# A change to a kernel

A Trainium2 kernel in Tile for eight cores. Each change is traced through the code before it is run; then its result is given, and at the end why.

## The reference

~~~python
import numpy as np
import jax
import jax.numpy as jnp
def _softmax(x, axis=-1):
    return jax.nn.softmax(x, axis=axis)
def _gelu(x):
    return jax.nn.gelu(x, approximate=True)
def _silu(x):
    return jax.nn.silu(x)
def _sigmoid(x):
    return jax.nn.sigmoid(x)
def _layernorm(x, axis=-1, eps=1e-05):
    m = jnp.mean(x, axis=axis, keepdims=True)
    v = jnp.var(x, axis=axis, keepdims=True)
    return (x - m) / jnp.sqrt(v + eps)
def _scatter_add(tgt, idx, src, axis=0):
    return tgt.at[idx].add(src)
def _segment_sum(src, seg, n):
    return jax.ops.segment_sum(src, seg, n)
kernel_name = 'mk_seq_preln_d1_jaxref_r4_5ad24f'
def setup_float32(seed: int=0):
    np.random.seed(seed)
    _w = jnp.asarray
    def _L0_attn_setup():
        import jax, jax.numpy as jnp
        import numpy as np
        EMB = 256
        HEADS = 16
        key = jax.random.key(0)
        ks = jax.random.split(key, 6)
        s = 1.0 / np.sqrt(EMB)
        x = jax.random.normal(ks[0], (2, 512, EMB), dtype=jnp.float32)
        Wk = jax.random.normal(ks[1], (EMB, EMB), dtype=jnp.float32) * s
        Wq = jax.random.normal(ks[2], (EMB, EMB), dtype=jnp.float32) * s
        Wv = jax.random.normal(ks[3], (EMB, EMB), dtype=jnp.float32) * s
        Wo = jax.random.normal(ks[4], (EMB, EMB), dtype=jnp.float32) * s
        bo = jax.random.normal(ks[5], (EMB,), dtype=jnp.float32) * s
        return {'x': x, 'Wk': Wk, 'Wq': Wq, 'Wv': Wv, 'Wo': Wo, 'bo': bo}
    _L0_attn_in = _L0_attn_setup()
    def _L0_ffn_setup():
        import jax, jax.numpy as jnp
        import numpy as np
        B, T, D = (4, 512, 256)
        H, DH, E, SEL = (8, 64, 5, 2)
        def _topk_mask(logits, k):
            _, idx = jax.lax.top_k(logits, k)
            return jnp.sum(jax.nn.one_hot(idx, logits.shape[-1], dtype=logits.dtype), axis=-2)
        key = jax.random.key(0)
        ks = jax.random.split(key, 7)
        s = 0.02
        x = jax.random.normal(ks[0], (B, T, D), dtype=jnp.float32)
        Wq = jax.random.normal(ks[1], (D, H * DH), dtype=jnp.float32) * s
        Wk = jax.random.normal(ks[2], (D, H * DH), dtype=jnp.float32) * s
        Ws = jax.random.normal(ks[3], (D, H * E), dtype=jnp.float32) * s
        Wd = jax.random.normal(ks[4], (D, H * E), dtype=jnp.float32) * s
        Wv = jax.random.normal(ks[5], (E, D, DH), dtype=jnp.float32) * s
        Wo = jax.random.normal(ks[6], (E, DH, D), dtype=jnp.float32) * s
        return {'x': x, 'Wq': Wq, 'Wk': Wk, 'Ws': Ws, 'Wd': Wd, 'Wv': Wv, 'Wo': Wo}
    _L0_ffn_in = _L0_ffn_setup()
    _d = {'L0_attn_x': _L0_attn_in['x'], 'L0_attn_Wk': _L0_attn_in['Wk'], 'L0_attn_Wq': _L0_attn_in['Wq'], 'L0_attn_Wv': _L0_attn_in['Wv'], 'L0_attn_Wo': _L0_attn_in['Wo'], 'L0_attn_bo': _L0_attn_in['bo'], 'L0_ffn_Wq': _L0_ffn_in['Wq'], 'L0_ffn_Wk': _L0_ffn_in['Wk'], 'L0_ffn_Ws': _L0_ffn_in['Ws'], 'L0_ffn_Wd': _L0_ffn_in['Wd'], 'L0_ffn_Wv': _L0_ffn_in['Wv'], 'L0_ffn_Wo': _L0_ffn_in['Wo']}
    _x0 = _d['L0_attn_x']
    _d['L0_attn_x'] = jax.random.normal(jax.random.fold_in(jax.random.key(0), 1), (32, 512, 256), dtype=_x0.dtype)
    del _x0
    return _d
def reference_float32(L0_attn_x, L0_attn_Wk, L0_attn_Wq, L0_attn_Wv, L0_attn_Wo, L0_attn_bo, L0_ffn_Wq, L0_ffn_Wk, L0_ffn_Ws, L0_ffn_Wd, L0_ffn_Wv, L0_ffn_Wo):
    def _L0_attn_ref(x, Wk, Wq, Wv, Wo, bo):
        import jax, jax.numpy as jnp
        import numpy as np
        EMB = 256
        HEADS = 16
        b, seq, emb = x.shape
        h = HEADS
        hd = emb // h
        k = (x @ Wk.T).reshape(b, seq, h, hd).transpose(0, 2, 1, 3)
        q = (x @ Wq.T).reshape(b, seq, h, hd).transpose(0, 2, 1, 3)
        v = (x @ Wv.T).reshape(b, seq, h, hd).transpose(0, 2, 1, 3)
        scores = jnp.einsum('bhqd,bhkd->bhqk', q, k) / jnp.sqrt(jnp.float32(emb))
        attn = jax.nn.softmax(scores, axis=-1)
        out = jnp.einsum('bhqk,bhkd->bhqd', attn, v)
        out = out.transpose(0, 2, 1, 3).reshape(b, seq, emb)
        return out @ Wo.T + bo
    def _L0_ffn_ref(x, Wq, Wk, Ws, Wd, Wv, Wo):
        import jax, jax.numpy as jnp
        import numpy as np
        B, T, D = (4, 512, 256)
        H, DH, E, SEL = (8, 64, 5, 2)
        def _topk_mask(logits, k):
            _, idx = jax.lax.top_k(logits, k)
            return jnp.sum(jax.nn.one_hot(idx, logits.shape[-1], dtype=logits.dtype), axis=-2)
        e, d, dh = Wv.shape
        h = Wq.shape[1] // dh
        b, t, _ = x.shape
        scale = dh ** (-0.5)
        q = (x @ Wq).reshape(b, t, h, dh).transpose(0, 2, 1, 3)
        k = (x @ Wk).reshape(b, t, h, dh).transpose(0, 2, 1, 3)
        gl_v = (x @ Ws).reshape(b, t, h, e)
        wv = _topk_mask(gl_v, SEL) * jax.nn.sigmoid(gl_v)
        xv = jnp.einsum('btd,edk->btek', x, Wv)
        v = jnp.einsum('bthe,btek->bhtk', wv, xv)
        scores = jnp.einsum('bhid,bhjd->bhij', q * scale, k)
        probs = jax.nn.softmax(scores, axis=-1)
        attn = jnp.einsum('bhij,bhjd->bihd', probs, v)
        gl_o = (x @ Wd).reshape(b, t, h, e)
        mask_o = _topk_mask(gl_o, SEL)
        out = jnp.einsum('bthe,bthk,ekd->btd', mask_o, attn, Wo)
        return out
    x = L0_attn_x
    x = x + _L0_attn_ref(_layernorm(x, axis=-1), L0_attn_Wk, L0_attn_Wq, L0_attn_Wv, L0_attn_Wo, L0_attn_bo)
    x = x + _L0_ffn_ref(_layernorm(x, axis=-1), L0_ffn_Wq, L0_ffn_Wk, L0_ffn_Ws, L0_ffn_Wd, L0_ffn_Wv, L0_ffn_Wo)
    return x
_drawn_inputs = setup_float32
def setup_float32(seed=0):
    import zlib
    import numpy as np
    out = dict(_drawn_inputs(seed))
    spreads = {}
    factors = {'L0_attn_Wk': 2.908,
     'L0_attn_Wq': 2.859,
     'L0_ffn_Wq': 8.0,
     'L0_ffn_Wk': 8.0,
     'L0_ffn_Ws': 6.204,
     'L0_ffn_Wd': 5.668,
     'L0_ffn_Wv': 2.857,
     'L0_ffn_Wo': 2.765}
    for name, (base, spread) in spreads.items():
        noise = np.random.default_rng([zlib.crc32(name.encode()), seed]).standard_normal(out[name].shape)
        drawn = base * np.exp(spread * noise) if base else spread * noise
        out[name] = jnp.asarray(drawn.astype(out[name].dtype))
    for name, factor in factors.items():
        out[name] = (out[name] * factor).astype(out[name].dtype)
    return out
def setup_inputs():
    return {k: jnp.asarray(v).astype(jnp.bfloat16) for k, v in setup_float32(0).items()}
def reference(**inputs):
    out = reference_float32(**{k: v.astype(jnp.float32) for k, v in inputs.items()})
    return jax.tree.map(lambda v: v.astype(jnp.bfloat16), out)
~~~

## The kernel

This version passes the check below.

~~~python
import concourse.tile as tile
import concourse.bass as bass
from concourse import mybir
from concourse.masks import make_identity
dt = mybir.dt
A = mybir.AluOpType
F = mybir.ActivationFunctionType
AX = mybir.AxisListType
BF = dt.bfloat16
FP = dt.float32
HF = dt.float16
NB = 4
def input_shard_spec():
    return {"L0_attn_x": (("core_a", "core_b", "hbm"), None, None)}
def kernel(tc, ins, outs):
    nc = tc.nc
    x = ins["L0_attn_x"]
    out = outs[0]
    eps_ln = 1e-5
    from contextlib import ExitStack
    with ExitStack() as es:
        cst = es.enter_context(tc.sbuf_pool(name="cst", bufs=1))
        b2 = es.enter_context(tc.sbuf_pool(name="b2", bufs=2))
        b3 = es.enter_context(tc.sbuf_pool(name="b3", bufs=3))
        pp = es.enter_context(tc.sbuf_pool(name="pp", bufs=6))
        psS = es.enter_context(tc.psum_pool(name="psS", bufs=3))
        psM = es.enter_context(tc.psum_pool(name="psM", bufs=2))
        xt = [cst.tile([128, 4, 256], BF, name=f"x{b}") for b in range(NB)]
        for b in range(1):
            nc.sync.dma_start(out=xt[b][:], in_=x[b].rearrange("(p t) d -> p t d", t=4))
        ident = cst.tile([128, 128], BF, name="ident")
        make_identity(nc, ident[:])
        identh = cst.tile([128, 128], HF, name="identh")
        nc.vector.tensor_copy(identh[:], ident[:])
        wnat = {}
        for i, n in enumerate(["Wk", "Wq", "Wv", "Wo"]):
            wnat[n] = cst.tile([128, 2, 256], BF, name=f"nat{n}")
            eng = nc.scalar if i % 2 == 0 else nc.sync
            eng.dma_start(out=wnat[n][:], in_=ins["L0_attn_" + n][:].rearrange("(c p) i -> p c i", p=128))
        for b in range(1, NB):
            nc.sync.dma_start(out=xt[b][:], in_=x[b].rearrange("(p t) d -> p t d", t=4))
        bo = cst.tile([128, 256], BF, name="bo")
        nc.gpsimd.memset(bo[:], 0.0)
        nc.sync.dma_start(out=bo[0:1, :], in_=ins["L0_attn_bo"][:].unsqueeze(0))
        ones0 = cst.tile([128, 128], BF, name="ones0")
        nc.gpsimd.memset(ones0[:], 0.0)
        nc.gpsimd.memset(ones0[0:1, :], 1.0)
        wq2 = cst.tile([128, 2, 512], BF, name="wq2")
        nc.sync.dma_start(out=wq2[:], in_=ins["L0_ffn_Wq"][:].rearrange("(c p) n -> p c n", p=128))
        wk2 = cst.tile([128, 2, 512], BF, name="wk2")
        nc.sync.dma_start(out=wk2[:], in_=ins["L0_ffn_Wk"][:].rearrange("(c p) n -> p c n", p=128))
        wvg = cst.tile([128, 2, 400], BF, name="wvg")
        for c in range(2):
            nc.sync.dma_start(out=wvg[:, c, 0:320].rearrange("p (e k) -> p e k", e=5),
                              in_=ins["L0_ffn_Wv"][:, 128 * c:128 * c + 128, :].rearrange("e p k -> p e k"))
        nc.sync.dma_start(out=wvg[:, :, 320:360], in_=ins["L0_ffn_Ws"][:].rearrange("(c p) n -> p c n", p=128))
        nc.sync.dma_start(out=wvg[:, :, 360:400], in_=ins["L0_ffn_Wd"][:].rearrange("(c p) n -> p c n", p=128))
        wo2 = cst.tile([128, 3, 256], BF, name="wo2")
        nc.gpsimd.memset(wo2[:, 2, :], 0.0)
        wo2f = ins["L0_ffn_Wo"][:].rearrange("e k d -> (e k) d")
        nc.sync.dma_start(out=wo2[:, 0:2, :], in_=wo2f[0:256, :].rearrange("(c p) d -> p c d", p=128))
        nc.sync.dma_start(out=wo2[0:64, 2, :], in_=wo2f[256:320, :])
        mhalf = cst.tile([128, 4], FP, name="mhalf")
        nc.gpsimd.memset(mhalf[:], -0.5)
        V1 = [cst.tile([128, 4, 16, 18], HF, name=f"V1_{i}") for i in range(2)]
        V2 = [cst.tile([128, 4, 8, 66], HF, name=f"V2_{i}") for i in range(2)]
        U = [cst.tile([128, 4, 384], HF, name=f"U_{i}") for i in range(2)]
        for i in range(2):
            nc.gpsimd.memset(V1[i][:], 1.0)
            nc.gpsimd.memset(V2[i][:], 1.0)
            nc.gpsimd.memset(U[i][:], 0.0)
        R1 = cst.tile([128, NB, 64], FP, name="R1")
        R2 = cst.tile([128, NB, 32], FP, name="R2")
        wT = {}
        for n in ["Wk", "Wq", "Wv", "Wo"]:
            tp = psM.tile([128, 2, 256], BF, name="m")
            for c in range(2):
                for k in range(2):
                    nc.tensor.transpose(tp[:, k, 128 * c:128 * c + 128], wnat[n][:, c, 128 * k:128 * k + 128], ident[:])
            if n == "Wk":
                for par in range(2):
                    t = cst.tile([128, 2, 256], BF, name=f"wTk{par}")
                    nc.vector.memset(t[:], 0.0)
                    v = lambda a: a.rearrange("p c (s two d) -> p (c s) two d", two=2, d=16)[:, :, par, :]
                    nc.vector.tensor_copy(v(t[:]), v(tp[:]))
                    wT[f"Wk{par}"] = t
            else:
                t = cst.tile([128, 2, 256], BF, name=f"wT{n}")
                nc.vector.tensor_copy(t[:], tp[:])
                wT[n] = t
        st = [dict() for _ in range(NB)]
        def layernorm_T(src, b, which):
            bs = b3.tile([128, 4, 6], FP, name="bs")
            mv = b3.tile([128, 4, 2], FP, name="mv")
            for t in range(4):
                nc.vector.bn_stats(bs[:, t, :], src[:, t, :])
                nc.vector.bn_aggr(mv[:, t, :], bs[:, t, :])
            ve = b3.tile([128, 4], FP, name="ve")
            nc.vector.tensor_scalar(ve[:], mv[:, :, 1], eps_ln, None, A.add)
            rs = b3.tile([128, 4], FP, name="rs")
            nc.gpsimd.tensor_tensor(rs[:], ve[:], mhalf[:], A.pow)
            nm = b3.tile([128, 4], FP, name="nm")
            nc.vector.scalar_tensor_tensor(nm[:], mv[:, :, 0], -1.0, rs[:], A.mult, A.mult)
            xn = b2.tile([128, 4, 256], HF, name="xn")
            for t in range(4):
                nc.gpsimd.tensor_scalar(xn[:, t, :], src[:, t, :], rs[:, t:t + 1], nm[:, t:t + 1], A.mult, A.add)
            tp = psM.tile([128, 2, 512], HF, name="m")
            for k in range(2):
                for t in range(4):
                    nc.tensor.transpose(tp[:, k, 128 * t:128 * t + 128], xn[:, t, 128 * k:128 * k + 128], identh[:])
            xT = b2.tile([128, 2, 512], HF, name=f"xT{which}")
            nc.vector.tensor_copy(xT[:], tp[:])
            return xT
        def prep1(b):
            xT = layernorm_T(xt[b], b, 1)
            qT = b2.tile([128, 2, 512], HF, name="q1T")
            kT = b2.tile([128, 2, 2, 512], HF, name="k1T")
            for c in range(2):
                for par in range(2):
                    ps = psM.tile([128, 512], FP, name="m")
                    for k in range(2):
                        nc.tensor.matmul(ps[:], wT[f"Wk{par}"][:, k, 128 * c:128 * c + 128], xT[:, k, :], start=(k == 0), stop=(k == 1))
                    nc.vector.tensor_copy(kT[:, c, par, :], ps[:])
                ps = psM.tile([128, 512], FP, name="m")
                for k in range(2):
                    nc.tensor.matmul(ps[:], wT["Wq"][:, k, 128 * c:128 * c + 128], xT[:, k, :], start=(k == 0), stop=(k == 1))
                nc.vector.tensor_copy(qT[:, c, :], ps[:])
            for tpair in range(2):
                ps = psM.tile([128, 2, 256], FP, name="m")
                for j in range(2):
                    t = 2 * tpair + j
                    for k in range(2):
                        nc.tensor.matmul(ps[:, j, :], xT[:, k, 128 * t:128 * t + 128], wT["Wv"][:, k, :], start=(k == 0), stop=(k == 1))
                nc.vector.tensor_copy(V1[b % 2][:, 2 * tpair:2 * tpair + 2, :, 0:16], ps[:].rearrange("p t (h d) -> p t h d", d=16))
            st[b].update(q1=qT, k1=kT)
        def attn1(b):
            qT, kT = st[b]["q1"], st[b]["k1"]
            O1 = b2.tile([128, 4, 256], HF, name="O1")
            for c in range(2):
                for par in range(2):
                    acc = None
                    for qt in range(4):
                        S = [psS.tile([128, 2, 4, 128], FP, name="S") for _ in range(2)]
                        for kt in range(4):
                            for s in range(4):
                                nc.tensor.matmul(S[s // 2][:, s % 2, kt, :], kT[32 * s:32 * s + 32, c, par, 128 * kt:128 * kt + 128],
                                                 qT[32 * s:32 * s + 32, c, 128 * qt:128 * qt + 128], start=True, stop=True)
                        P = []
                        for i in range(2):
                            p = pp.tile([128, 2, 4, 128], BF, name="P")
                            nc.scalar.activation(p[:], S[i][:], F.Exp, scale=1.0 / 16.0)
                            P.append(p)
                        if qt % 2 == 0:
                            acc = psM.tile([128, 2, 4, 17], FP, name="m")
                        for s in range(4):
                            h = 8 * c + 2 * s + par
                            for kt in range(4):
                                nc.tensor.matmul(acc[:, qt % 2, s, :], P[s // 2][:, s % 2, kt, :], V1[b % 2][:, kt, h, 0:17],
                                                 start=(kt == 0), stop=(kt == 3))
                        if qt % 2 == 1:
                            o = ((c * 2 + par) * 2 + qt // 2) * 8
                            r = R1[:, b, o:o + 8].rearrange("p (t s) -> p t s", t=2)
                            nc.vector.reciprocal(r, acc[:, :, :, 16])
                            dst = O1[:, qt - 1:qt + 1, 128 * c:128 * c + 128].rearrange("p t (s two d) -> p t s two d", two=2, d=16)[:, :, :, par, :]
                            nc.vector.tensor_tensor(dst, acc[:, :, :, 0:16], r.unsqueeze(3).broadcast_to([128, 2, 4, 16]), A.mult)
            st[b]["O1"] = O1
        def mid(b):
            O1 = st[b]["O1"]
            tp = psM.tile([128, 2, 512], HF, name="m")
            for k in range(2):
                for t in range(4):
                    nc.tensor.transpose(tp[:, k, 128 * t:128 * t + 128], O1[:, t, 128 * k:128 * k + 128], identh[:])
            oT = b2.tile([128, 2, 512], HF, name="oT")
            nc.vector.tensor_copy(oT[:], tp[:])
            x2 = b3.tile([128, 4, 256], FP, name="x2")
            for tpair in range(2):
                ps = psM.tile([128, 2, 256], FP, name="m")
                for j in range(2):
                    t = 2 * tpair + j
                    for k in range(2):
                        nc.tensor.matmul(ps[:, j, :], oT[:, k, 128 * t:128 * t + 128], wT["Wo"][:, k, :], start=(k == 0), stop=False)
                    nc.tensor.matmul(ps[:, j, :], ones0[:], bo[:], start=False, stop=True)
                nc.vector.tensor_tensor(x2[:, 2 * tpair:2 * tpair + 2, :], ps[:], xt[b][:, 2 * tpair:2 * tpair + 2, :], A.add)
            st[b]["x2"] = x2
            xT = layernorm_T(x2, b, 2)
            xv = b2.tile([128, 4, 320], HF, name="xv")
            gl = b2.tile([128, 4, 16, 5], FP, name="gl")
            for t in range(4):
                ps = psM.tile([128, 400], FP, name="m")
                for k in range(2):
                    nc.tensor.matmul(ps[:], xT[:, k, 128 * t:128 * t + 128], wvg[:, k, :], start=(k == 0), stop=(k == 1))
                nc.vector.tensor_scalar(xv[:, t, :], ps[:, 0:320], 0.5, None, A.mult)
                nc.vector.tensor_copy(gl[:, t, :, :], ps[:, 320:400].rearrange("p (g e) -> p g e", e=5))
            glf = gl[:].rearrange("p t g e -> p (t g) e")
            th = b2.tile([128, 4, 40], FP, name="th")
            nc.scalar.activation(th[:], gl[:, :, 0:8, :], F.Tanh, scale=0.5)
            m1 = b2.tile([128, 64], FP, name="m1")
            nc.vector.tensor_reduce(m1[:], glf, AX.X, A.max)
            eq = b2.tile([128, 64, 5], FP, name="eq")
            m1b = m1[:].unsqueeze(2).broadcast_to([128, 64, 5])
            nc.vector.tensor_tensor(eq[:], glf, m1b, A.is_equal)
            nc.vector.scalar_tensor_tensor(eq[:], eq[:], -1e30, glf, A.mult, A.add)
            nc.vector.tensor_reduce(m1[:], eq[:], AX.X, A.max)
            msk = b2.tile([128, 4, 80], HF, name="msk")
            nc.vector.tensor_tensor(msk[:].rearrange("p t (g e) -> p (t g) e", e=5), glf, m1b, A.is_ge)
            wv = b2.tile([128, 4, 40, 2], HF, name="wv")
            mo = b2.tile([128, 4, 40, 2], HF, name="mo")
            for t in range(4):
                nc.vector.scalar_tensor_tensor(wv[:, t, :, :], th[:, t, :].unsqueeze(2).broadcast_to([128, 40, 2]), 1.0,
                                               msk[:, t, 0:40].unsqueeze(2).broadcast_to([128, 40, 2]), A.add, A.mult)
            nc.vector.tensor_copy(mo[:], msk[:, :, 40:80].unsqueeze(3).broadcast_to([128, 4, 40, 2]))
            st[b]["mo"] = mo
            q2 = b2.tile([128, 4, 512], HF, name="q2")
            k2 = b2.tile([128, 4, 512], HF, name="k2")
            for p in range(4):
                for w, d in ((wq2, q2), (wk2, k2)):
                    ps = psM.tile([128, 512], FP, name="m")
                    for k in range(2):
                        nc.tensor.matmul(ps[:], w[:, k, 128 * p:128 * p + 128], xT[:, k, :], start=(k == 0), stop=(k == 1))
                    nc.vector.tensor_copy(d[:, p, :], ps[:])
            st[b].update(q2=q2, k2=k2)
            for t in range(4):
                pr = b2.tile([128, 8, 5, 64], HF, name="pr")
                moe_prod(pr, xv[:, t, :].rearrange("p (e k) -> p e k", e=5).unsqueeze(1).broadcast_to([128, 8, 5, 64]), wv[:, t, :, :])
                s1 = b2.tile([128, 8, 2, 64], HF, name="s1")
                nc.gpsimd.tensor_tensor(s1[:], pr[:, :, 0:2, :], pr[:, :, 2:4, :], A.add)
                s2 = b2.tile([128, 8, 64], HF, name="s2")
                nc.gpsimd.tensor_tensor(s2[:], s1[:, :, 0, :], s1[:, :, 1, :], A.add)
                nc.gpsimd.tensor_tensor(V2[b % 2][:, t, :, 0:64], s2[:], pr[:, :, 4, :], A.add)
        def moe_prod(pr, a, w):
            nc.vector.tensor_tensor(pr[:].rearrange("p h e (a b) -> p h e a b", b=2),
                                    a.rearrange("p h e (a b) -> p h e a b", b=2),
                                    w.rearrange("p (h e) b -> p h e b", e=5).unsqueeze(3).broadcast_to([128, 8, 5, 32, 2]), A.mult)
        def attn2(b):
            q2, k2 = st[b]["q2"], st[b]["k2"]
            O2 = b2.tile([128, 4, 8, 64], HF, name="O2")
            st[b]["O2"] = O2
            for qh in range(2):
                for p in range(4):
                    S = [psS.tile([128, 4, 256], FP, name="S") for _ in range(2)]
                    for kt in range(4):
                        for h in range(2):
                            nc.tensor.matmul(S[h][:, kt, :], k2[64 * h:64 * h + 64, p, 128 * kt:128 * kt + 128],
                                             q2[64 * h:64 * h + 64, p, 256 * qh:256 * qh + 256], start=True, stop=True)
                    P = []
                    for h in range(2):
                        pt = pp.tile([128, 4, 256], BF, name="P")
                        nc.scalar.activation(pt[:], S[h][:], F.Exp, scale=0.125)
                        P.append(pt)
                    acc = psM.tile([128, 2, 2, 65], FP, name="m")
                    for h in range(2):
                        for j in range(2):
                            for kt in range(4):
                                nc.tensor.matmul(acc[:, j, h, :], P[h][:, kt, 128 * j:128 * j + 128], V2[b % 2][:, kt, 2 * p + h, 0:65],
                                                 start=(kt == 0), stop=(kt == 3))
                    o = (qh * 4 + p) * 4
                    r = R2[:, b, o:o + 4].rearrange("p (t s) -> p t s", t=2)
                    nc.vector.reciprocal(r, acc[:, :, :, 64])
                    nc.vector.tensor_tensor(O2[:, 2 * qh:2 * qh + 2, 2 * p:2 * p + 2, :], acc[:, :, :, 0:64],
                                            r.unsqueeze(3).broadcast_to([128, 2, 2, 64]), A.mult)
        def fin(b, cc):
            O2, mo, x2 = st[b]["O2"], st[b]["mo"], st[b]["x2"]
            Ub = U[b % 2]
            y = b2.tile([128, 4, 256], BF, name="y")
            for tpair in range(2):
                uT = b2.tile([128, 2, 3, 128], HF, name="uT")
                tp = psM.tile([128, 2, 3, 128], HF, name="m")
                for j in range(2):
                    t = 2 * tpair + j
                    pr = b2.tile([128, 8, 5, 64], HF, name="pr")
                    moe_prod(pr, O2[:, t, :, :].unsqueeze(2).broadcast_to([128, 8, 5, 64]), mo[:, t, :, :])
                    prf = pr[:].rearrange("p h e k -> p h (e k)")
                    s1 = b2.tile([128, 4, 320], HF, name="o1s")
                    nc.gpsimd.tensor_tensor(s1[:], prf[:, 0:4, :], prf[:, 4:8, :], A.add)
                    s2 = b2.tile([128, 2, 320], HF, name="o2s")
                    nc.gpsimd.tensor_tensor(s2[:], s1[:, 0:2, :], s1[:, 2:4, :], A.add)
                    nc.gpsimd.tensor_tensor(Ub[:, t, 0:320], s2[:, 0, :], s2[:, 1, :], A.add)
                    for k in range(3):
                        nc.tensor.transpose(tp[:, j, k, :], Ub[:, t, 128 * k:128 * k + 128], identh[:])
                nc.vector.tensor_copy(uT[:], tp[:])
                ps = psM.tile([128, 2, 256], FP, name="m")
                for j in range(2):
                    for k in range(3):
                        nc.tensor.matmul(ps[:, j, :], uT[:, j, k, :], wo2[:, k, :], start=(k == 0), stop=(k == 2))
                nc.vector.tensor_tensor(y[:, 2 * tpair:2 * tpair + 2, :], ps[:], x2[:, 2 * tpair:2 * tpair + 2, :], A.add)
            cc.remote_dma_broadcast_einops(every[b][:], y[:].rearrange("p t d -> p (t d)"), remote_sem=cc.sems[b], repeat="R p f -> S R p f")
            cc.wait_inc(cc.sems[b], 16, acquire=[every[b][:]])
            nc.sync.dma_start(out=out[:].rearrange("(r b) (p t) d -> b r p (t d)", b=NB, t=4)[b], in_=every[b][:])
        every = [nc.dram_tensor(f"ev{b}", [8, 128, 1024], BF) for b in range(NB)]
        with tc.collective(replica_groups=[list(range(8))], shared_outs=[e[:] for e in every], sems=NB) as cc:
            prep1(0)
            attn1(0)
            prep1(1)
            mid(0)
            attn1(1)
            prep1(2)
            mid(1)
            attn2(0)
            attn1(2)
            fin(0, cc)
            prep1(3)
            attn2(1)
            mid(2)
            attn1(3)
            fin(1, cc)
            attn2(2)
            mid(3)
            fin(2, cc)
            attn2(3)
            fin(3, cc)
~~~

## The check

Each version is built for the chip and then run in the instruction-level simulator with its race detector on. The run must end, and the outputs must be finite and agree with the reference within bounds. A version can fail by a data race, a semaphore race, a deadlock, NaN or inf, wrong values, a read of memory that it has not written, or a refusal by the build. The simulator fills memory that was never written with NaN and refuses most reads of bytes that still belong to an earlier tile. Tile gives a tile its slot at its first write; tiles of one tag take their slots in the order in which the code first writes them, while other ready work may be reordered; a deadlock over slots is found when the kernel is built.

## Change 1, to the kernel above

~~~diff
--- before.py
+++ after.py
@@ -22,7 +22,7 @@
         cst = es.enter_context(tc.sbuf_pool(name="cst", bufs=1))
         b2 = es.enter_context(tc.sbuf_pool(name="b2", bufs=2))
         b3 = es.enter_context(tc.sbuf_pool(name="b3", bufs=3))
-        pp = es.enter_context(tc.sbuf_pool(name="pp", bufs=6))
+        pp = es.enter_context(tc.sbuf_pool(name="pp", bufs=8))
         psS = es.enter_context(tc.psum_pool(name="psS", bufs=3))
         psM = es.enter_context(tc.psum_pool(name="psM", bufs=2))
         xt = [cst.tile([128, 4, 256], BF, name=f"x{b}") for b in range(NB)]
@@ -64,11 +64,13 @@
         nc.gpsimd.memset(mhalf[:], -0.5)
         V1 = [cst.tile([128, 4, 16, 18], HF, name=f"V1_{i}") for i in range(2)]
         V2 = [cst.tile([128, 4, 8, 66], HF, name=f"V2_{i}") for i in range(2)]
-        U = [cst.tile([128, 4, 384], HF, name=f"U_{i}") for i in range(2)]
+        PR = [cst.tile([128, 2624], HF, name=f"PR{i}") for i in range(2)]
+        SS = [cst.tile([128, 1344], HF, name=f"SS{i}") for i in range(2)]
         for i in range(2):
             nc.gpsimd.memset(V1[i][:], 1.0)
             nc.gpsimd.memset(V2[i][:], 1.0)
-            nc.gpsimd.memset(U[i][:], 0.0)
+            nc.gpsimd.memset(PR[i][:, 2560:2624], 0.0)
+            nc.gpsimd.memset(SS[i][:, 1280:1344], 0.0)
         R1 = cst.tile([128, NB, 64], FP, name="R1")
         R2 = cst.tile([128, NB, 32], FP, name="R2")
         wT = {}
@@ -77,19 +79,14 @@
             for c in range(2):
                 for k in range(2):
                     nc.tensor.transpose(tp[:, k, 128 * c:128 * c + 128], wnat[n][:, c, 128 * k:128 * k + 128], ident[:])
-            if n == "Wk":
-                for par in range(2):
-                    t = cst.tile([128, 2, 256], BF, name=f"wTk{par}")
-                    nc.vector.memset(t[:], 0.0)
-                    v = lambda a: a.rearrange("p c (s two d) -> p (c s) two d", two=2, d=16)[:, :, par, :]
-                    nc.vector.tensor_copy(v(t[:]), v(tp[:]))
-                    wT[f"Wk{par}"] = t
-            else:
-                t = cst.tile([128, 2, 256], BF, name=f"wT{n}")
-                nc.vector.tensor_copy(t[:], tp[:])
-                wT[n] = t
+            t = cst.tile([128, 2, 256], BF, name=f"wT{n}")
+            nc.vector.tensor_copy(t[:], tp[:])
+            wT[n] = t
+        pmask = cst.tile([128, 2], FP, name="pmask")
+        for par in range(2):
+            nc.vector.tensor_reduce(pmask[:, par:par + 1], ident[:].rearrange("p (s two d) -> p s two d", two=2, d=16)[:, :, par, :], AX.XY, A.add)
         st = [dict() for _ in range(NB)]
-        def layernorm_T(src, b, which):
+        def ln_apply(src):
             bs = b3.tile([128, 4, 6], FP, name="bs")
             mv = b3.tile([128, 4, 2], FP, name="mv")
             for t in range(4):
@@ -104,27 +101,36 @@
             xn = b2.tile([128, 4, 256], HF, name="xn")
             for t in range(4):
                 nc.gpsimd.tensor_scalar(xn[:, t, :], src[:, t, :], rs[:, t:t + 1], nm[:, t:t + 1], A.mult, A.add)
+            return xn
+        def transpose_all(src, name):
             tp = psM.tile([128, 2, 512], HF, name="m")
             for k in range(2):
                 for t in range(4):
-                    nc.tensor.transpose(tp[:, k, 128 * t:128 * t + 128], xn[:, t, 128 * k:128 * k + 128], identh[:])
-            xT = b2.tile([128, 2, 512], HF, name=f"xT{which}")
-            nc.vector.tensor_copy(xT[:], tp[:])
-            return xT
+                    nc.tensor.transpose(tp[:, k, 128 * t:128 * t + 128], src[:, t, 128 * k:128 * k + 128], identh[:])
+            d = b2.tile([128, 2, 512], HF, name=name)
+            nc.vector.tensor_copy(d[:], tp[:])
+            return d
         def prep1(b):
-            xT = layernorm_T(xt[b], b, 1)
+            xn = ln_apply(xt[b])
+            yield 0, 4
+            xT = transpose_all(xn, "xT1")
+            yield 0.6, 1
             qT = b2.tile([128, 2, 512], HF, name="q1T")
             kT = b2.tile([128, 2, 2, 512], HF, name="k1T")
             for c in range(2):
+                ps = psM.tile([128, 512], FP, name="m")
+                for k in range(2):
+                    nc.tensor.matmul(ps[:], wT["Wk"][:, k, 128 * c:128 * c + 128], xT[:, k, :], start=(k == 0), stop=(k == 1))
+                kd = b2.tile([128, 512], HF, name="kd")
+                nc.vector.tensor_copy(kd[:], ps[:])
                 for par in range(2):
-                    ps = psM.tile([128, 512], FP, name="m")
-                    for k in range(2):
-                        nc.tensor.matmul(ps[:], wT[f"Wk{par}"][:, k, 128 * c:128 * c + 128], xT[:, k, :], start=(k == 0), stop=(k == 1))
-                    nc.vector.tensor_copy(kT[:, c, par, :], ps[:])
+                    nc.vector.tensor_scalar(kT[:, c, par, :], kd[:], pmask[:, par:par + 1], None, A.mult)
+                yield 0.55, 0
                 ps = psM.tile([128, 512], FP, name="m")
                 for k in range(2):
                     nc.tensor.matmul(ps[:], wT["Wq"][:, k, 128 * c:128 * c + 128], xT[:, k, :], start=(k == 0), stop=(k == 1))
                 nc.vector.tensor_copy(qT[:, c, :], ps[:])
+                yield 0.55, 0
             for tpair in range(2):
                 ps = psM.tile([128, 2, 256], FP, name="m")
                 for j in range(2):
@@ -132,46 +138,11 @@
                     for k in range(2):
                         nc.tensor.matmul(ps[:, j, :], xT[:, k, 128 * t:128 * t + 128], wT["Wv"][:, k, :], start=(k == 0), stop=(k == 1))
                 nc.vector.tensor_copy(V1[b % 2][:, 2 * tpair:2 * tpair + 2, :, 0:16], ps[:].rearrange("p t (h d) -> p t h d", d=16))
+                yield 0.55, 0
             st[b].update(q1=qT, k1=kT)
-        def attn1(b):
-            qT, kT = st[b]["q1"], st[b]["k1"]
-            O1 = b2.tile([128, 4, 256], HF, name="O1")
-            for c in range(2):
-                for par in range(2):
-                    acc = None
-                    for qt in range(4):
-                        S = [psS.tile([128, 2, 4, 128], FP, name="S") for _ in range(2)]
-                        for kt in range(4):
-                            for s in range(4):
-                                nc.tensor.matmul(S[s // 2][:, s % 2, kt, :], kT[32 * s:32 * s + 32, c, par, 128 * kt:128 * kt + 128],
-                                                 qT[32 * s:32 * s + 32, c, 128 * qt:128 * qt + 128], start=True, stop=True)
-                        P = []
-                        for i in range(2):
-                            p = pp.tile([128, 2, 4, 128], BF, name="P")
-                            nc.scalar.activation(p[:], S[i][:], F.Exp, scale=1.0 / 16.0)
-                            P.append(p)
-                        if qt % 2 == 0:
-                            acc = psM.tile([128, 2, 4, 17], FP, name="m")
-                        for s in range(4):
-                            h = 8 * c + 2 * s + par
-                            for kt in range(4):
-                                nc.tensor.matmul(acc[:, qt % 2, s, :], P[s // 2][:, s % 2, kt, :], V1[b % 2][:, kt, h, 0:17],
-                                                 start=(kt == 0), stop=(kt == 3))
-                        if qt % 2 == 1:
-                            o = ((c * 2 + par) * 2 + qt // 2) * 8
-                            r = R1[:, b, o:o + 8].rearrange("p (t s) -> p t s", t=2)
-                            nc.vector.reciprocal(r, acc[:, :, :, 16])
-                            dst = O1[:, qt - 1:qt + 1, 128 * c:128 * c + 128].rearrange("p t (s two d) -> p t s two d", two=2, d=16)[:, :, :, par, :]
-                            nc.vector.tensor_tensor(dst, acc[:, :, :, 0:16], r.unsqueeze(3).broadcast_to([128, 2, 4, 16]), A.mult)
-            st[b]["O1"] = O1
         def mid(b):
-            O1 = st[b]["O1"]
-            tp = psM.tile([128, 2, 512], HF, name="m")
-            for k in range(2):
-                for t in range(4):
-                    nc.tensor.transpose(tp[:, k, 128 * t:128 * t + 128], O1[:, t, 128 * k:128 * k + 128], identh[:])
-            oT = b2.tile([128, 2, 512], HF, name="oT")
-            nc.vector.tensor_copy(oT[:], tp[:])
+            oT = transpose_all(st[b]["O1"], "oT")
+            yield 0.6, 1
             x2 = b3.tile([128, 4, 256], FP, name="x2")
             for tpair in range(2):
                 ps = psM.tile([128, 2, 256], FP, name="m")
@@ -181,8 +152,12 @@
                         nc.tensor.matmul(ps[:, j, :], oT[:, k, 128 * t:128 * t + 128], wT["Wo"][:, k, :], start=(k == 0), stop=False)
                     nc.tensor.matmul(ps[:, j, :], ones0[:], bo[:], start=False, stop=True)
                 nc.vector.tensor_tensor(x2[:, 2 * tpair:2 * tpair + 2, :], ps[:], xt[b][:, 2 * tpair:2 * tpair + 2, :], A.add)
+                yield 0.8, 0
             st[b]["x2"] = x2
-            xT = layernorm_T(x2, b, 2)
+            xn = ln_apply(x2)
+            yield 0, 5
+            xT = transpose_all(xn, "xT2")
+            yield 0.6, 1
             xv = b2.tile([128, 4, 320], HF, name="xv")
             gl = b2.tile([128, 4, 16, 5], FP, name="gl")
             for t in range(4):
@@ -191,6 +166,7 @@
                     nc.tensor.matmul(ps[:], xT[:, k, 128 * t:128 * t + 128], wvg[:, k, :], start=(k == 0), stop=(k == 1))
                 nc.vector.tensor_scalar(xv[:, t, :], ps[:, 0:320], 0.5, None, A.mult)
                 nc.vector.tensor_copy(gl[:, t, :, :], ps[:, 320:400].rearrange("p (g e) -> p g e", e=5))
+                yield 0.45, 0
             glf = gl[:].rearrange("p t g e -> p (t g) e")
             th = b2.tile([128, 4, 40], FP, name="th")
             nc.scalar.activation(th[:], gl[:, :, 0:8, :], F.Tanh, scale=0.5)
@@ -208,103 +184,197 @@
             for t in range(4):
                 nc.vector.scalar_tensor_tensor(wv[:, t, :, :], th[:, t, :].unsqueeze(2).broadcast_to([128, 40, 2]), 1.0,
                                                msk[:, t, 0:40].unsqueeze(2).broadcast_to([128, 40, 2]), A.add, A.mult)
-            nc.vector.tensor_copy(mo[:], msk[:, :, 40:80].unsqueeze(3).broadcast_to([128, 4, 40, 2]))
             st[b]["mo"] = mo
             q2 = b2.tile([128, 4, 512], HF, name="q2")
             k2 = b2.tile([128, 4, 512], HF, name="k2")
+            st[b].update(q2=q2, k2=k2)
+            def vtile(t):
+                pr = b2.tile([128, 8, 5, 64], HF, name="pr")
+                for hh in range(2):
+                    moe_prod(pr[:, 4 * hh:4 * hh + 4], xv[:, t, :].rearrange("p (e k) -> p e k", e=5).unsqueeze(1).broadcast_to([128, 4, 5, 64]),
+                             wv[:, t, 20 * hh:20 * hh + 20, :], 4)
+                s1 = b2.tile([128, 8, 2, 64], HF, name="s1")
+                nc.gpsimd.tensor_tensor(s1[:], pr[:, :, 0:2, :], pr[:, :, 2:4, :], A.add)
+                s2 = b2.tile([128, 8, 64], HF, name="s2")
+                nc.gpsimd.tensor_tensor(s2[:], s1[:, :, 0, :], s1[:, :, 1, :], A.add)
+                nc.gpsimd.tensor_tensor(V2[b % 2][:, t, :, 0:64], s2[:], pr[:, :, 4, :], A.add)
             for p in range(4):
+                vtile(p)
                 for w, d in ((wq2, q2), (wk2, k2)):
                     ps = psM.tile([128, 512], FP, name="m")
                     for k in range(2):
                         nc.tensor.matmul(ps[:], w[:, k, 128 * p:128 * p + 128], xT[:, k, :], start=(k == 0), stop=(k == 1))
                     nc.vector.tensor_copy(d[:, p, :], ps[:])
-            st[b].update(q2=q2, k2=k2)
-            for t in range(4):
-                pr = b2.tile([128, 8, 5, 64], HF, name="pr")
-                moe_prod(pr, xv[:, t, :].rearrange("p (e k) -> p e k", e=5).unsqueeze(1).broadcast_to([128, 8, 5, 64]), wv[:, t, :, :])
-                s1 = b2.tile([128, 8, 2, 64], HF, name="s1")
-                nc.gpsimd.tensor_tensor(s1[:], pr[:, :, 0:2, :], pr[:, :, 2:4, :], A.add)
-                s2 = b2.tile([128, 8, 64], HF, name="s2")
-                nc.gpsimd.tensor_tensor(s2[:], s1[:, :, 0, :], s1[:, :, 1, :], A.add)
-                nc.gpsimd.tensor_tensor(V2[b % 2][:, t, :, 0:64], s2[:], pr[:, :, 4, :], A.add)
-        def moe_prod(pr, a, w):
-            nc.vector.tensor_tensor(pr[:].rearrange("p h e (a b) -> p h e a b", b=2),
+                    yield 0.55, 0
+            nc.vector.tensor_copy(mo[:], msk[:, :, 40:80].unsqueeze(3).broadcast_to([128, 4, 40, 2]))
+        def moe_prod(pr, a, w, h):
+            nc.vector.tensor_tensor(pr.rearrange("p h e (a b) -> p h e a b", b=2),
                                     a.rearrange("p h e (a b) -> p h e a b", b=2),
-                                    w.rearrange("p (h e) b -> p h e b", e=5).unsqueeze(3).broadcast_to([128, 8, 5, 32, 2]), A.mult)
-        def attn2(b):
-            q2, k2 = st[b]["q2"], st[b]["k2"]
-            O2 = b2.tile([128, 4, 8, 64], HF, name="O2")
-            st[b]["O2"] = O2
-            for qh in range(2):
-                for p in range(4):
-                    S = [psS.tile([128, 4, 256], FP, name="S") for _ in range(2)]
+                                    w.rearrange("p (h e) b -> p h e b", e=5).unsqueeze(3).broadcast_to([128, h, 5, 32, 2]), A.mult)
+        def fin(b, cc, tiles, pool_add):
+            O2, mo, x2, y = st[b]["O2"], st[b]["mo"], st[b]["x2"], st[b]["y"]
+            for t in tiles:
+                pr = PR[t % 2]
+                for hh in range(2):
+                    moe_prod(pr[:, 1280 * hh:1280 * hh + 1280].rearrange("p (h e k) -> p h e k", h=4, e=5),
+                             O2[:, t, 4 * hh:4 * hh + 4, :].unsqueeze(2).broadcast_to([128, 4, 5, 64]), mo[:, t, 20 * hh:20 * hh + 20, :], 4)
+                if pool_add:
+                    src, nh = SS[t % 2], 4
+                    nc.gpsimd.tensor_tensor(src[:, 0:1280], pr[:, 0:1280], pr[:, 1280:2560], A.add)
+                    yield 0, 3
+                else:
+                    src, nh = pr, 8
+                    yield 0, 1
+                tp = psM.tile([128, 3, 128], FP, name="m")
+                for k in range(3):
+                    for h in range(nh):
+                        nc.tensor.matmul(tp[:, k, :], src[:, 320 * h + 128 * k:320 * h + 128 * k + 128], identh[:], start=(h == 0), stop=(h == nh - 1))
+                uT = b2.tile([128, 3, 128], HF, name="uT")
+                nc.vector.tensor_copy(uT[:], tp[:])
+                yield 0.07 * 3 * nh, 1
+                ps = psM.tile([128, 256], FP, name="m")
+                for k in range(3):
+                    nc.tensor.matmul(ps[:], uT[:, k, :], wo2[:, k, :], start=(k == 0), stop=(k == 2))
+                nc.vector.tensor_tensor(y[:, t, :], ps[:], x2[:, t, :], A.add)
+                yield 0.4, 0
+                if t == 3:
+                    cc.remote_dma_broadcast_einops(every[b][:], y[:].rearrange("p t d -> p (t d)"), remote_sem=cc.sems[b], repeat="R p f -> S R p f")
+                    yield 0, 4
+                    cc.wait_inc(cc.sems[b], 16, acquire=[every[b][:]])
+                    nc.sync.dma_start(out=out[:].rearrange("(r b) (p t) d -> b r p (t d)", b=NB, t=4)[b], in_=every[b][:])
+        class A1:
+            def __init__(self, b, c, par, qt):
+                self.b, self.c, self.par, self.qt = b, c, par, qt
+            def S(self):
+                b, c, par, qt = self.b, self.c, self.par, self.qt
+                if "O1" not in st[b]:
+                    st[b]["O1"] = b2.tile([128, 4, 256], HF, name="O1")
+                qT, kT = st[b]["q1"], st[b]["k1"]
+                S = [psS.tile([128, 2, 4, 128], FP, name="S") for _ in range(2)]
+                for kt in range(4):
+                    for s in range(4):
+                        nc.tensor.matmul(S[s // 2][:, s % 2, kt, :], kT[32 * s:32 * s + 32, c, par, 128 * kt:128 * kt + 128],
+                                         qT[32 * s:32 * s + 32, c, 128 * qt:128 * qt + 128], start=True, stop=True)
+                self.P = []
+                for i in range(2):
+                    p = pp.tile([128, 2, 4, 128], BF, name="P")
+                    nc.scalar.activation(p[:], S[i][:], F.Exp, scale=1.0 / 16.0)
+                    self.P.append(p)
+            def pv(self, acc):
+                b = self.b
+                for s in range(4):
+                    h = 8 * self.c + 2 * s + self.par
                     for kt in range(4):
-                        for h in range(2):
-                            nc.tensor.matmul(S[h][:, kt, :], k2[64 * h:64 * h + 64, p, 128 * kt:128 * kt + 128],
-                                             q2[64 * h:64 * h + 64, p, 256 * qh:256 * qh + 256], start=True, stop=True)
-                    P = []
+                        nc.tensor.matmul(acc[:, self.qt % 2, s, :], self.P[s // 2][:, s % 2, kt, :], V1[b % 2][:, kt, h, 0:17],
+                                         start=(kt == 0), stop=(kt == 3))
+            def PV(self, prev):
+                if self.qt % 2 == 0:
+                    return 0
+                b, c, par, qt = self.b, self.c, self.par, self.qt
+                acc = psM.tile([128, 2, 4, 17], FP, name="m")
+                prev.pv(acc)
+                self.pv(acc)
+                o = ((c * 2 + par) * 2 + qt // 2) * 8
+                r = R1[:, b, o:o + 8].rearrange("p (t s) -> p t s", t=2)
+                nc.vector.reciprocal(r, acc[:, :, :, 16])
+                dst = st[b]["O1"][:, qt - 1:qt + 1, 128 * c:128 * c + 128].rearrange("p t (s two d) -> p t s two d", two=2, d=16)[:, :, :, par, :]
+                nc.vector.tensor_tensor(dst, acc[:, :, :, 0:16], r.unsqueeze(3).broadcast_to([128, 2, 4, 16]), A.mult)
+                return 1.0
+        class A2:
+            def __init__(self, b, qh, p):
+                self.b, self.qh, self.p = b, qh, p
+            def S(self):
+                b, qh, p = self.b, self.qh, self.p
+                if "O2" not in st[b]:
+                    st[b]["O2"] = b2.tile([128, 4, 8, 64], HF, name="O2")
+                    st[b]["y"] = b2.tile([128, 4, 256], BF, name="y")
+                q2, k2 = st[b]["q2"], st[b]["k2"]
+                S = [psS.tile([128, 4, 256], FP, name="S") for _ in range(2)]
+                for kt in range(4):
                     for h in range(2):
-                        pt = pp.tile([128, 4, 256], BF, name="P")
-                        nc.scalar.activation(pt[:], S[h][:], F.Exp, scale=0.125)
-                        P.append(pt)
-                    acc = psM.tile([128, 2, 2, 65], FP, name="m")
-                    for h in range(2):
-                        for j in range(2):
-                            for kt in range(4):
-                                nc.tensor.matmul(acc[:, j, h, :], P[h][:, kt, 128 * j:128 * j + 128], V2[b % 2][:, kt, 2 * p + h, 0:65],
-                                                 start=(kt == 0), stop=(kt == 3))
-                    o = (qh * 4 + p) * 4
-                    r = R2[:, b, o:o + 4].rearrange("p (t s) -> p t s", t=2)
-                    nc.vector.reciprocal(r, acc[:, :, :, 64])
-                    nc.vector.tensor_tensor(O2[:, 2 * qh:2 * qh + 2, 2 * p:2 * p + 2, :], acc[:, :, :, 0:64],
-                                            r.unsqueeze(3).broadcast_to([128, 2, 2, 64]), A.mult)
-        def fin(b, cc):
-            O2, mo, x2 = st[b]["O2"], st[b]["mo"], st[b]["x2"]
-            Ub = U[b % 2]
-            y = b2.tile([128, 4, 256], BF, name="y")
-            for tpair in range(2):
-                uT = b2.tile([128, 2, 3, 128], HF, name="uT")
-                tp = psM.tile([128, 2, 3, 128], HF, name="m")
-                for j in range(2):
-                    t = 2 * tpair + j
-                    pr = b2.tile([128, 8, 5, 64], HF, name="pr")
-                    moe_prod(pr, O2[:, t, :, :].unsqueeze(2).broadcast_to([128, 8, 5, 64]), mo[:, t, :, :])
-                    prf = pr[:].rearrange("p h e k -> p h (e k)")
-                    s1 = b2.tile([128, 4, 320], HF, name="o1s")
-                    nc.gpsimd.tensor_tensor(s1[:], prf[:, 0:4, :], prf[:, 4:8, :], A.add)
-                    s2 = b2.tile([128, 2, 320], HF, name="o2s")
-                    nc.gpsimd.tensor_tensor(s2[:], s1[:, 0:2, :], s1[:, 2:4, :], A.add)
-                    nc.gpsimd.tensor_tensor(Ub[:, t, 0:320], s2[:, 0, :], s2[:, 1, :], A.add)
-                    for k in range(3):
-                        nc.tensor.transpose(tp[:, j, k, :], Ub[:, t, 128 * k:128 * k + 128], identh[:])
-                nc.vector.tensor_copy(uT[:], tp[:])
-                ps = psM.tile([128, 2, 256], FP, name="m")
-                for j in range(2):
-                    for k in range(3):
-                        nc.tensor.matmul(ps[:, j, :], uT[:, j, k, :], wo2[:, k, :], start=(k == 0), stop=(k == 2))
-                nc.vector.tensor_tensor(y[:, 2 * tpair:2 * tpair + 2, :], ps[:], x2[:, 2 * tpair:2 * tpair + 2, :], A.add)
-            cc.remote_dma_broadcast_einops(every[b][:], y[:].rearrange("p t d -> p (t d)"), remote_sem=cc.sems[b], repeat="R p f -> S R p f")
-            cc.wait_inc(cc.sems[b], 16, acquire=[every[b][:]])
-            nc.sync.dma_start(out=out[:].rearrange("(r b) (p t) d -> b r p (t d)", b=NB, t=4)[b], in_=every[b][:])
+                        nc.tensor.matmul(S[h][:, kt, :], k2[64 * h:64 * h + 64, p, 128 * kt:128 * kt + 128],
+                                         q2[64 * h:64 * h + 64, p, 256 * qh:256 * qh + 256], start=True, stop=True)
+                self.P = []
+                for h in range(2):
+                    pt = pp.tile([128, 4, 256], BF, name="P")
+                    nc.scalar.activation(pt[:], S[h][:], F.Exp, scale=0.125)
+                    self.P.append(pt)
+            def PV(self, prev):
+                b, qh, p, P = self.b, self.qh, self.p, self.P
+                acc = psM.tile([128, 2, 2, 65], FP, name="m")
+                for h in range(2):
+                    for j in range(2):
+                        for kt in range(4):
+                            nc.tensor.matmul(acc[:, j, h, :], P[h][:, kt, 128 * j:128 * j + 128], V2[b % 2][:, kt, 2 * p + h, 0:65],
+                                             start=(kt == 0), stop=(kt == 3))
+                o = (qh * 4 + p) * 4
+                r = R2[:, b, o:o + 4].rearrange("p (t s) -> p t s", t=2)
+                nc.vector.reciprocal(r, acc[:, :, :, 64])
+                nc.vector.tensor_tensor(st[b]["O2"][:, 2 * qh:2 * qh + 2, 2 * p:2 * p + 2, :], acc[:, :, :, 0:64],
+                                        r.unsqueeze(3).broadcast_to([128, 2, 2, 64]), A.mult)
+                return 0.6
+        a1 = lambda b: [("a1", b, A1(b, c, par, qt)) for c in range(2) for par in range(2) for qt in range(4)]
+        a2 = lambda b: [("a2", b, A2(b, qh, p)) for qh in range(2) for p in range(4)]
+        phases = a1(0) + a1(1) + a2(0) + a1(2) + a1(3) + a2(1) + a2(2) + a2(3)
+        LAG = 2
         every = [nc.dram_tensor(f"ev{b}", [8, 128, 1024], BF) for b in range(NB)]
         with tc.collective(replica_groups=[list(range(8))], shared_outs=[e[:] for e in every], sems=NB) as cc:
-            prep1(0)
-            attn1(0)
-            prep1(1)
-            mid(0)
-            attn1(1)
-            prep1(2)
-            mid(1)
-            attn2(0)
-            attn1(2)
-            fin(0, cc)
-            prep1(3)
-            attn2(1)
-            mid(2)
-            attn1(3)
-            fin(1, cc)
-            attn2(2)
-            mid(3)
-            fin(2, cc)
-            attn2(3)
-            fin(3, cc)
+            threads = []
+            done = set()
+            now = 0
+            def start(key, gen, delay):
+                threads.append([key, gen, now + delay])
+            def step(th):
+                try:
+                    cost, delay = next(th[1])
+                    th[2] = now + delay
+                    return cost
+                except StopIteration:
+                    threads.remove(th)
+                    done.add(th[0])
+                    finished(th[0])
+                    return 0
+            def finished(key):
+                if key == ("p", 0):
+                    start(("p", 1), prep1(1), 0)
+                elif key[0] == "p" and key[1] in (1, 2):
+                    b = key[1] + 1
+                    if b == 2:
+                        start(("p", 2), prep1(2), 0)
+                elif key == ("m", 0):
+                    start(("p", 3), prep1(3), 8)
+            def aux(budget):
+                while budget > 0:
+                    for th in threads:
+                        if th[2] <= now:
+                            budget -= step(th)
+                            break
+                    else:
+                        return
+            def drain(key):
+                while key not in done:
+                    step([t for t in threads if t[0] == key][0])
+            with tc.manual_schedule(engines={mybir.EngineType.PE, mybir.EngineType.Activation}):
+                start(("p", 0), prep1(0), 0)
+                drain(("p", 0))
+                n = len(phases)
+                for i in range(n + LAG):
+                    now = i
+                    budget = 1.3
+                    if i < n:
+                        kind, b, ph = phases[i]
+                        drain(("p" if kind == "a1" else "m", b))
+                        ph.S()
+                    j = i - LAG
+                    if j >= 0:
+                        kind, b, ph = phases[j]
+                        budget -= ph.PV(phases[j - 1][2] if j else None)
+                        last = j == n - 1 or phases[j + 1][:2] != (kind, b)
+                        if last and kind == "a1":
+                            start(("m", b), mid(b), 1)
+                        if kind == "a2" and ph.p == 3:
+                            tl = [0, 1] if ph.qh == 0 else [2, 3]
+                            start(("f", b, ph.qh), fin(b, cc, tl, b < 3 or ph.qh == 0), 1)
+                    aux(budget)
+                while threads:
+                    step(threads[0])
~~~

### Trace

1. Hunks in order.
- `pp` goes from 6 to 8 buffers.
- `U` is replaced by `PR` (2×[128,2624] HF) and `SS` (2×[128,1344] HF), each with its last 64 columns zeroed.
- The parity copies of `Wk` become one `wTWk` plus `pmask`.
- `layernorm_T` is split into `ln_apply` and `transpose_all`.
- `prep1` becomes a generator and gains tag `kd`.
- `mid` becomes a generator, with `vtile` interleaved with the q2/k2 projections.
- `fin` becomes a generator that sums heads by matmul with `identh` into an FP `m` tile.
- `attn1`/`attn2` become the classes `A1`/`A2`, with PV issued `LAG = 2` phases after S.
- A cooperative driver under `manual_schedule` for PE and Activation sets the code order.

2. `pmask`. Row p of `ident` has its single one at column p = 32s + 16·two + d. Summing the columns of parity `par` gives 1 when p belongs to that parity, else 0. K rows masked by it equal K from a weight with the other parity zeroed. The operand is an FP [128,1] pointer scalar, which VectorE may take. This matches the old `kT`.

3. `fin` extents. In `PR`, h=7, k=2 ends at 320·7+256+128 = 2624, the tile width. In `SS`, h=3, k=2 ends at 960+384 = 1344, also the width. The k=2 chunk takes 64 columns of the next head. They land in rows 64–127 of `uT[:, 2, :]` and meet `wo2[64:128, 2, :]`, set to zero by `memset(wo2[:, 2, :], 0.0)`. The last head reads the zeroed pad. `tp` [128,3,128] FP is 1536 bytes, one bank; its three groups run one after another on disjoint columns.

4. `pp` occupancy. PV of an even `qt` is put off to the following odd phase. At an odd i, S is issued before PV, so phases i−3..i hold P: 4×2 = 8 tiles, and `bufs=8`. PE frees the oldest pair in that phase's PV. It fits exactly.

5. Driver, start. `drain(("p", 0))` runs before the loop with `now = 0`; `finished` then starts `prep1(1)` with delay 0. When `prep1(1)` ends, `key[1] in (1, 2)` gives b=2 and `start(("p", 2), prep1(2), 0)`. Nothing in that branch asks whether `a1(0)` has ended. `prep1(2)` writes `V1[2 % 2]` = `V1[0]`, which `A1.pv` of batch 0 reads. Question: does the write come in code before the last PV of batch 0?

6. `prep1(1)` trips. PV costs 0 on even j and 1.0 on odd j, so the aux budget is 1.3 or 0.3.
- i=0: `ln_apply`, ready again at 4.
- i=4 (budget 1.3): transposes, 0.6, ready at 5.
- i=5 (0.3): K c=0, budget −0.25.
- i=6 (1.3): Q c=0, K c=1, Q c=1, leaving −0.35.
- i=7 (0.3): V tpair 0.
- i=8 (1.3): V tpair 1, leaving 0.75; the next step ends the generator, so `prep1(2)` is started and its `ln_apply` runs, ready at 12.

7. `prep1(2)` trips, same pattern.
- i=12: transposes.
- i=13: K c=0.
- i=14: Q c=0, K c=1, Q c=1.
- i=15 (j=13, budget 0.3): V tpair 0, whose copy writes `V1[0][:, 0:2, :, 0:16]`.
- i=16 (j=14, budget 1.3): V tpair 1, writing `V1[0][:, 2:4, :, 0:16]`.

8. Last PV of batch 0. Phases 14 and 15 are c=1, par=1, qt=2,3. At i=16, j=14 has an even `qt` and `PV` returns 0 with no matmul. At i=17, j=15 issues `prev.pv(acc)` and `self.pv(acc)`, reading `V1[b % 2][:, kt, h, 0:17]` for h = 9, 11, 13, 15 and kt = 0..3. Both copies of step 7 stand earlier in the code. `V1` is one fixed `cst` tile, not a rotating one, so no slot holds back the second writer.

9. Is it a race? Dependencies follow code order: the copies wait for PV(12,13), and PV(14,15) waits for the copies. The accesses are ordered, but in the wrong direction. Batch 0's probabilities for heads 9, 11, 13, 15 and query tiles 2 and 3 multiply batch 2's values, all finite. The ones column 16 is untouched, so the reciprocal stays sound. In the version before, `attn1(0)` came wholly before `prep1(2)`.

10. Does a deadlock come first? `k1T` and `q1T` have two buffers, so batch 2's tiles need batch 0's slots, still read by S at i=14 and i=15. The first `kT` write of batch 2 comes from code at i=13, so it waits for S15. On PE before S15 stand K c=0, Q c=0, K c=1, Q c=1. The K banks are emptied through `kd` (two slots, c=0 and c=1), which needs no batch-0 slot. The Q copies wait with both `m` slots held, yet all four matmul groups can be issued, then S15, which uses only `psS`. VectorE is not in the manual set, so the second `kd` copy, being ready, can go before the blocked mask operations. No cycle is forced, though this rests on that reordering.

11. Other reuses. `mid(0)` starts at 18 and finishes by the drain at i=32; `prep1(3)` starts at 40, after batch 1's last PV at i=33, so `V1[1]` is safe. `mid(2)` starts at 58 and writes `V2[0]` after a2(0)'s last PV at 41. `mid(3)` starts at 74, waits on layer norm until 81, and its first `vtile` follows five further steps, past a2(1)'s last PV at i=81. Only the `V1[0]` order is wrong.

12. Size. Four of sixteen heads are wrong for half the tokens of one of four batches per core, with values drawn from an unrelated sequence. With the Wk and Wq factors near 2.9 the softmax is moderately peaked, so head outputs are not averaged to near zero. The error passes through `Wo`, the residual and the second layer, well above bf16 rounding.

13. Weighing. The clobbered `V1[0]` is fixed by code order and happens on every schedule. A slot deadlock around i=14 is possible only if VectorE cannot reorder. The forecast is finite, wrong values.

Verdict before the run: it gives wrong values (chance of passing: 5 in 100).

### Result

The version gave wrong values.

~~~text
AssertionError: relative error 6.045048e-01 > 2e-2
assert 0.6045048356398126 < 0.02
~~~

## Trying a fix

The error 6.045048e-01 against 2e-2 has two sources; the message does not divide it. Steps 5 to 9 found one: prep1(2) rewrites V1[0] at i=15 and 16, before the PV of i=17. The other is the same slip in PR and SS. Budget 0.7 goes to mid(3) through i=87. At i=88 its drain ends it, and zero-cost steps then run for fin(1) qh=1, t=2, and for fin(2) qh=0, t=0. Both write PR[0] and SS[0]; the matmuls of t=2 come no earlier than i=91 and sum batch 2. The change's fixed PR and SS and its concurrent fin threads set this off. A repair must start prep1(2) after batch 0's last PV and run one fin at a time; extra buffers would only move the bound.

~~~diff
--- before.py
+++ after.py
@@ -338,8 +338,4 @@
                 if key == ("p", 0):
                     start(("p", 1), prep1(1), 0)
-                elif key[0] == "p" and key[1] in (1, 2):
-                    b = key[1] + 1
-                    if b == 2:
-                        start(("p", 2), prep1(2), 0)
                 elif key == ("m", 0):
                     start(("p", 3), prep1(3), 8)
@@ -347,5 +343,6 @@
                 while budget > 0:
                     for th in threads:
-                        if th[2] <= now:
+                        first = [o for o in threads if o[0][0] == "f"][:1]
+                        if th[2] <= now and (th[0][0] != "f" or th is first[0]):
                             budget -= step(th)
                             break
@@ -373,4 +370,6 @@
                         if last and kind == "a1":
                             start(("m", b), mid(b), 1)
+                            if b == 0:
+                                start(("p", 2), prep1(2), 1)
                         if kind == "a2" and ph.p == 3:
                             tl = [0, 1] if ph.qh == 0 else [2, 3]
~~~

The copies into V1[0] move to i=32, after the PV of i=17, and mid(0) still ends at 32. Each fin tile is read before the next is produced. Fins slip past the loop, so batch 3's first O2 write at i=90 waits for fin(1)'s later products on VectorE. These need no later TensorE work, so reordering should avoid a slot deadlock; that is the main risk. No tile or buffer is added. Chance of passing: 85 in 100.

The patched version passed the check.

The pass bears out the two reorderings together; neither ran alone, and the patched version was not run on a chip. The patch cures both faults and gives up overlap of `prep1(2)` with batch 0's attention and between fins. "must" and "only move the bound" overstate: holding back only the V copies, and a private `SS` pair per fin thread, would also do. The slip is in `SS` alone. `PR[0]` is rewritten too, but the Pool add that reads it is issued in the same step as the products, and the one thread whose matmuls read `PR` directly, `fin(3)` with qh=1, runs after all the others. `prep1(3)` still relies on a delay of 8; its start belongs after a1(1)'s last PV.

## Why change 1 failed

Dependencies follow the order in which the code issues the accesses. A fixed `cst` tile has no spare slot, so a refill issued before the last read is ordered ahead of it; all is finite, and only values fail. Before the change `attn1(0)` stood wholly before `prep1(2)`, and each `fin` ended before the next began. A chip running this order would compute the same wrong values.

The trace in hindsight. Steps 5 to 9 decided it for `V1[0]`, and their counts hold. The patched version starts `prep1(2)` only after that last PV.

Step 11 is false twice. "Only the `V1[0]` order is wrong": `SS[0]` is also overwritten between fill and read, at i=88 and 90 before i=92, and so is `SS[1]`, filled at i=93 and overwritten at i=94 and 95 before i=96; the trace checked `fin` only for extents. "waits on layer norm until 81": `ln_apply` runs at i=77 and gives 82; the first `vtile` is at 85, so `V2[1]` is still safe.

Step 10 rested on VectorE reordering; the run ended with values, so no deadlock arose. Step 12 guessed the size, counting the first fault alone; each fault's share was not run.

To carry over. When phases become interleaved generators, list every fixed, non-rotating buffer and run the driver's budgets by hand: each refill must be issued after the last read of the previous contents, including across threads that yield between fill and read.
